# Filler matmuls on the tensor engine at the wait points of the layer-0 attention chunk

A Trainium2 kernel in raw Bass, reviewed for correctness before it was run.

## The reference

~~~python
import numpy as np
import jax
import jax.numpy as jnp
def _softmax(x, axis=-1):
    return jax.nn.softmax(x, axis=axis)
def _gelu(x):
    return jax.nn.gelu(x, approximate=True)
def _silu(x):
    return jax.nn.silu(x)
def _sigmoid(x):
    return jax.nn.sigmoid(x)
def _layernorm(x, axis=-1, eps=1e-05):
    m = jnp.mean(x, axis=axis, keepdims=True)
    v = jnp.var(x, axis=axis, keepdims=True)
    return (x - m) / jnp.sqrt(v + eps)
def _scatter_add(tgt, idx, src, axis=0):
    return tgt.at[idx].add(src)
def _segment_sum(src, seg, n):
    return jax.ops.segment_sum(src, seg, n)
kernel_name = 'mk_gnn_preln_d4_gnn_r8_49b0ad'
def setup_inputs(seed: int=0):
    np.random.seed(seed)
    _w = jnp.asarray
    def _rec_inputs():
        import jax
        import jax.numpy as jnp
        _gk = jax.random.key(seed)
        x = -0.000202 + 1 * jax.random.normal(jax.random.fold_in(_gk, 1), (6250, 128), jnp.float32)
        _s = jax.random.randint(jax.random.fold_in(_gk, 2), (100000,), 0, 6250, jnp.int32)
        _d = jax.random.randint(jax.random.fold_in(_gk, 3), (100000,), 0, 6250, jnp.int32)
        _loop = jnp.arange(6250, dtype=jnp.int32)
        src = jnp.concatenate([_s, _d, _loop])
        dst = jnp.concatenate([_d, _s, _loop])
        _o = jnp.argsort(dst, stable=True)
        src = src[_o]
        dst = dst[_o]
        edge_attr_3 = -0.000451519 + 1.00018 * jax.random.normal(jax.random.fold_in(_gk, 12), (206250, 3), jnp.float32)
        edge_weight = jax.random.uniform(jax.random.fold_in(_gk, 14), (206250,), jnp.float32, 0.0, 0.999998)
        return (x, src, dst, edge_attr_3, edge_weight)
    x, src, dst, edge_attr_3, edge_weight = _rec_inputs()
    def _L0_gnn_setup():
        import jax, jax.numpy as jnp
        import numpy as np
        N = 6250
        E = 200000
        IN = 128
        H = 4
        F = 32
        D = H * F
        key = jax.random.key(seed)
        ks = jax.random.split(key, 8)
        return {'x': jax.random.normal(ks[0], (N, IN), jnp.float32), 'src': jax.random.randint(ks[1], (E,), 0, N, jnp.int32), 'dst': jax.random.randint(ks[2], (E,), 0, N, jnp.int32), 'W': jax.random.normal(ks[3], (IN, D), jnp.float32) / np.sqrt(IN).astype(np.float32), 'attn_l': jax.random.normal(ks[4], (H, F), jnp.float32), 'attn_r': jax.random.normal(ks[5], (H, F), jnp.float32), 'bias': jnp.zeros((D,), jnp.float32), 'Wo': jax.random.normal(ks[6], (D, D), jnp.float32) / np.sqrt(D).astype(np.float32), 'bo': jnp.zeros((D,), jnp.float32), 'gamma': jnp.ones((D,), jnp.float32), 'beta': jnp.zeros((D,), jnp.float32)}
    _L0_gnn_all = _L0_gnn_setup()
    _L0_gnn_in = {k: v for k, v in _L0_gnn_all.items() if k in ('W', 'attn_l', 'attn_r', 'bias', 'Wo', 'bo', 'gamma', 'beta')}
    del _L0_gnn_all
    def _L1_gnn_setup():
        import jax, jax.numpy as jnp
        import numpy as np
        N_NODES = 6250
        N_EDGES = 100000
        IN_CH = 128
        OUT_CH = 128
        key = jax.random.key(seed)
        ks = jax.random.split(key, 8)
        x = jax.random.normal(ks[0], (N_NODES, IN_CH), dtype=jnp.float32)
        edge_index = jax.random.randint(ks[1], (2, N_EDGES), 0, N_NODES, dtype=jnp.int64)
        edge_weight = jax.random.uniform(ks[2], (N_EDGES,), dtype=jnp.float32)
        bound = 1.0 / np.sqrt(IN_CH)
        weight = jax.random.uniform(ks[3], (IN_CH, OUT_CH), minval=-bound, maxval=bound, dtype=jnp.float32)
        lin1_w = jax.random.uniform(ks[4], (OUT_CH, IN_CH), minval=-bound, maxval=bound, dtype=jnp.float32)
        lin1_b = jax.random.uniform(ks[5], (OUT_CH,), minval=-bound, maxval=bound, dtype=jnp.float32)
        lin2_w = jax.random.uniform(ks[6], (OUT_CH, IN_CH), minval=-bound, maxval=bound, dtype=jnp.float32)
        lin2_b = jax.random.uniform(ks[7], (OUT_CH,), minval=-bound, maxval=bound, dtype=jnp.float32)
        return {'x': x, 'edge_index': edge_index, 'edge_weight': edge_weight, 'weight': weight, 'lin1_w': lin1_w, 'lin1_b': lin1_b, 'lin2_w': lin2_w, 'lin2_b': lin2_b}
    _L1_gnn_all = _L1_gnn_setup()
    _L1_gnn_in = {k: v for k, v in _L1_gnn_all.items() if k in ('weight', 'lin1_w', 'lin1_b', 'lin2_w', 'lin2_b')}
    del _L1_gnn_all
    def _L2_gnn_setup():
        import jax, jax.numpy as jnp
        import numpy as np
        N = 6250
        E = 100000
        MUL = 32
        NB = 8
        R_MAX = 1.0
        AVG = 16.0
        SQ3 = 3.0 ** 0.5
        def _radial_embedding(r):
            x = jnp.clip(r / R_MAX, 0.0, 1.0)
            centers = jnp.arange(NB, dtype=jnp.float32) / (NB - 1)
            sigma = 1.0 / (NB - 1)
            emb = jnp.exp(-0.5 * ((x[:, None] - centers[None, :]) / sigma) ** 2)
            emb = emb * NB ** 0.5 * (r <= R_MAX).astype(jnp.float32)[:, None]
            return emb
        key = jax.random.key(seed)
        k = jax.random.split(key, 12)
        inp = {'node_feats': jax.random.normal(k[0], (N, 4 * MUL), dtype=jnp.float32), 'edge_vec': jax.random.normal(k[1], (E, 3), dtype=jnp.float32), 'edge_length': jax.random.uniform(k[2], (E,), dtype=jnp.float32), 'senders': jax.random.randint(k[3], (E,), 0, N, dtype=jnp.int32), 'receivers': jax.random.randint(k[4], (E,), 0, N, dtype=jnp.int32), 'num_nodes': N, 'W_up0': jax.random.normal(k[5], (MUL, MUL), dtype=jnp.float32), 'W_up1': jax.random.normal(k[6], (MUL, MUL), dtype=jnp.float32), 'mlp_w0': jax.random.normal(k[7], (NB, 64), dtype=jnp.float32) / NB ** 0.5, 'mlp_b0': jnp.zeros((64,), dtype=jnp.float32), 'mlp_w1': jax.random.normal(k[8], (64, 64), dtype=jnp.float32) / 8.0, 'mlp_b1': jnp.zeros((64,), dtype=jnp.float32), 'mlp_w2': jax.random.normal(k[9], (64, 4 * MUL), dtype=jnp.float32) / 8.0, 'mlp_b2': jnp.zeros((4 * MUL,), dtype=jnp.float32), 'W_out0': jax.random.normal(k[10], (2 * MUL, MUL), dtype=jnp.float32), 'W_out1': jax.random.normal(k[11], (2 * MUL, MUL), dtype=jnp.float32)}
        return inp
    _L2_gnn_all = _L2_gnn_setup()
    _L2_gnn_in = {k: v for k, v in _L2_gnn_all.items() if k in ('W_up0', 'W_up1', 'mlp_w0', 'mlp_b0', 'mlp_w1', 'mlp_b1', 'mlp_w2', 'mlp_b2', 'W_out0', 'W_out1')}
    del _L2_gnn_all
    def _L3_gnn_setup():
        import jax, jax.numpy as jnp
        import numpy as np
        N_NODES = 12500
        N_EDGES = 200000
        D = 128
        LN_EPS = 1e-05
        key = jax.random.key(seed)
        k_x, k_e, k_w, k_b = jax.random.split(key, 4)
        x = jax.random.normal(k_x, (N_NODES, D), dtype=jnp.float32)
        edge_index = jax.random.randint(k_e, (2, N_EDGES), 0, N_NODES, dtype=jnp.int32)
        W = jax.random.normal(k_w, (D, D), dtype=jnp.float32) / np.sqrt(D)
        bias = jax.random.normal(k_b, (D,), dtype=jnp.float32) * 0.02
        ln_gamma = jnp.ones((D,), dtype=jnp.float32)
        ln_beta = jnp.zeros((D,), dtype=jnp.float32)
        return {'x': x, 'edge_index': edge_index, 'W': W, 'bias': bias, 'ln_gamma': ln_gamma, 'ln_beta': ln_beta}
    _L3_gnn_all = _L3_gnn_setup()
    _L3_gnn_in = {k: v for k, v in _L3_gnn_all.items() if k in ('W', 'bias', 'ln_gamma', 'ln_beta')}
    del _L3_gnn_all
    return {'x': x, 'src': src, 'dst': dst, 'edge_attr_3': edge_attr_3, 'edge_weight': edge_weight, 'L0_gnn_W': _L0_gnn_in['W'], 'L0_gnn_attn_l': _L0_gnn_in['attn_l'], 'L0_gnn_attn_r': _L0_gnn_in['attn_r'], 'L0_gnn_bias': _L0_gnn_in['bias'], 'L0_gnn_Wo': _L0_gnn_in['Wo'], 'L0_gnn_bo': _L0_gnn_in['bo'], 'L0_gnn_gamma': _L0_gnn_in['gamma'], 'L0_gnn_beta': _L0_gnn_in['beta'], 'L1_gnn_weight': _L1_gnn_in['weight'], 'L1_gnn_lin1_w': _L1_gnn_in['lin1_w'], 'L1_gnn_lin1_b': _L1_gnn_in['lin1_b'], 'L1_gnn_lin2_w': _L1_gnn_in['lin2_w'], 'L1_gnn_lin2_b': _L1_gnn_in['lin2_b'], 'L2_gnn_W_up0': _L2_gnn_in['W_up0'], 'L2_gnn_W_up1': _L2_gnn_in['W_up1'], 'L2_gnn_mlp_w0': _L2_gnn_in['mlp_w0'], 'L2_gnn_mlp_b0': _L2_gnn_in['mlp_b0'], 'L2_gnn_mlp_w1': _L2_gnn_in['mlp_w1'], 'L2_gnn_mlp_b1': _L2_gnn_in['mlp_b1'], 'L2_gnn_mlp_w2': _L2_gnn_in['mlp_w2'], 'L2_gnn_mlp_b2': _L2_gnn_in['mlp_b2'], 'L2_gnn_W_out0': _L2_gnn_in['W_out0'], 'L2_gnn_W_out1': _L2_gnn_in['W_out1'], 'L3_gnn_W': _L3_gnn_in['W'], 'L3_gnn_bias': _L3_gnn_in['bias'], 'L3_gnn_ln_gamma': _L3_gnn_in['ln_gamma'], 'L3_gnn_ln_beta': _L3_gnn_in['ln_beta']}
def reference(x, src, dst, edge_attr_3, edge_weight, L0_gnn_W, L0_gnn_attn_l, L0_gnn_attn_r, L0_gnn_bias, L0_gnn_Wo, L0_gnn_bo, L0_gnn_gamma, L0_gnn_beta, L1_gnn_weight, L1_gnn_lin1_w, L1_gnn_lin1_b, L1_gnn_lin2_w, L1_gnn_lin2_b, L2_gnn_W_up0, L2_gnn_W_up1, L2_gnn_mlp_w0, L2_gnn_mlp_b0, L2_gnn_mlp_w1, L2_gnn_mlp_b1, L2_gnn_mlp_w2, L2_gnn_mlp_b2, L2_gnn_W_out0, L2_gnn_W_out1, L3_gnn_W, L3_gnn_bias, L3_gnn_ln_gamma, L3_gnn_ln_beta):
    import jax
    import jax.numpy as jnp
    def _L0_gnn_ref(x, src, dst, W, attn_l, attn_r, bias, Wo, bo, gamma, beta):
        import jax, jax.numpy as jnp
        import numpy as np
        N = 6250
        E = 200000
        IN = 128
        H = 4
        F = 32
        D = H * F
        h = (x @ W).reshape(-1, H, F)
        el = (h * attn_l).sum(-1)
        er = (h * attn_r).sum(-1)
        e = jax.nn.leaky_relu(el[src] + er[dst], 0.2)
        emax = jax.ops.segment_max(e, dst, num_segments=N)
        ee = jnp.exp(e - emax[dst])
        denom = jax.ops.segment_sum(ee, dst, num_segments=N)
        alpha = ee / denom[dst]
        msg = h[src] * alpha[:, :, None]
        rst = jax.ops.segment_sum(msg, dst, num_segments=N)
        out = rst.reshape(-1, D) + bias
        out = out @ Wo + bo
        mean = out.mean(0)
        var = out.var(0)
        return (out - mean) / jnp.sqrt(var + 1e-05) * gamma + beta
    def _L1_gnn_ref(x, edge_index, edge_weight, weight, lin1_w, lin1_b, lin2_w, lin2_b):
        import jax, jax.numpy as jnp
        import numpy as np
        N_NODES = 6250
        N_EDGES = 100000
        IN_CH = 128
        OUT_CH = 128
        num_nodes = x.shape[0]
        row, col = (edge_index[0], edge_index[1])
        ew = jnp.where(row == col, jnp.zeros((), x.dtype), edge_weight)
        h = x @ weight
        deg = jax.ops.segment_sum(ew, row, num_segments=num_nodes)
        h_j = ew[:, None] * h[col]
        aggr_out = jax.ops.segment_sum(h_j, row, num_segments=num_nodes)
        out = deg[:, None] * (x @ lin1_w.T + lin1_b) + aggr_out + (x @ lin2_w.T + lin2_b)
        return out
    def _L2_gnn_ref(node_feats, edge_vec, edge_length, senders, receivers, num_nodes, W_up0, W_up1, mlp_w0, mlp_b0, mlp_w1, mlp_b1, mlp_w2, mlp_b2, W_out0, W_out1):
        import jax, jax.numpy as jnp
        import numpy as np
        N = 6250
        E = 100000
        MUL = 32
        NB = 8
        R_MAX = 1.0
        AVG = 16.0
        SQ3 = 3.0 ** 0.5
        def _radial_embedding(r):
            x = jnp.clip(r / R_MAX, 0.0, 1.0)
            centers = jnp.arange(NB, dtype=jnp.float32) / (NB - 1)
            sigma = 1.0 / (NB - 1)
            emb = jnp.exp(-0.5 * ((x[:, None] - centers[None, :]) / sigma) ** 2)
            emb = emb * NB ** 0.5 * (r <= R_MAX).astype(jnp.float32)[:, None]
            return emb
        f32 = jnp.float32
        rhat = edge_vec / (jnp.linalg.norm(edge_vec, axis=-1, keepdims=True) + 1e-12)
        Y1 = SQ3 * rhat
        emb = _radial_embedding(edge_length)
        h = jax.nn.silu(emb @ mlp_w0 + mlp_b0)
        h = jax.nn.silu(h @ mlp_w1 + mlp_b1)
        w = (h @ mlp_w2 + mlp_b2).reshape(-1, 4, MUL)
        s = node_feats[:, :MUL]
        v = node_feats[:, MUL:].reshape(-1, MUL, 3)
        xs = s @ W_up0 / f32(MUL) ** 0.5
        xv = jnp.einsum('nmc,mk->nkc', v, W_up1) / f32(MUL) ** 0.5
        ss = xs[senders]
        vv = xv[senders]
        m0 = w[:, 0] * ss
        m1 = w[:, 1][:, :, None] * ss[:, :, None] * Y1[:, None, :]
        m2 = w[:, 2][:, :, None] * vv
        m3 = w[:, 3] * (jnp.einsum('emc,ec->em', vv, Y1) / SQ3)
        mid_s = jnp.concatenate([m0, m3], axis=1)
        mid_v = jnp.concatenate([m1, m2], axis=1)
        msg_s = jax.ops.segment_sum(mid_s, receivers, num_segments=num_nodes)
        msg_v = jax.ops.segment_sum(mid_v, receivers, num_segments=num_nodes)
        out_s = msg_s @ W_out0 / f32(2 * MUL) ** 0.5
        out_v = jnp.einsum('nmc,mk->nkc', msg_v, W_out1) / f32(2 * MUL) ** 0.5
        out = jnp.concatenate([out_s, out_v.reshape(-1, 3 * MUL)], axis=1)
        return out / max(AVG, 1e-08)
    def _L3_gnn_ref(x, edge_index, W, bias, ln_gamma, ln_beta):
        import jax, jax.numpy as jnp
        import numpy as np
        N_NODES = 12500
        N_EDGES = 200000
        D = 128
        LN_EPS = 1e-05
        N = x.shape[0]
        h = x @ W
        loops = jnp.arange(N, dtype=edge_index.dtype)
        src = jnp.concatenate([edge_index[0], loops])
        dst = jnp.concatenate([edge_index[1], loops])
        deg = jax.ops.segment_sum(jnp.ones_like(src, dtype=h.dtype), dst, num_segments=N)
        dinv = jnp.where(deg > 0, jax.lax.rsqrt(deg), 0.0)
        norm = dinv[src] * dinv[dst]
        agg = jax.ops.segment_sum(h[src] * norm[:, None], dst, num_segments=N)
        agg = agg + bias
        mu = jnp.mean(agg, axis=-1, keepdims=True)
        var = jnp.mean(jnp.square(agg - mu), axis=-1, keepdims=True)
        y = (agg - mu) * jax.lax.rsqrt(var + LN_EPS) * ln_gamma + ln_beta
        y = jax.nn.relu(y)
        return y + x
    edge_index = jnp.stack([src, dst])
    h = jnp.maximum(_layernorm(x, axis=-1), 0.0)
    x = x + _L0_gnn_ref(h, src, dst, L0_gnn_W, L0_gnn_attn_l, L0_gnn_attn_r, L0_gnn_bias, L0_gnn_Wo, L0_gnn_bo, L0_gnn_gamma, L0_gnn_beta)
    h = jnp.maximum(_layernorm(x, axis=-1), 0.0)
    x = x + _L1_gnn_ref(h, edge_index, edge_weight, L1_gnn_weight, L1_gnn_lin1_w, L1_gnn_lin1_b, L1_gnn_lin2_w, L1_gnn_lin2_b)
    h = jnp.maximum(_layernorm(x, axis=-1), 0.0)
    x = x + _L2_gnn_ref(h, edge_attr_3, edge_weight, src, dst, 6250, L2_gnn_W_up0, L2_gnn_W_up1, L2_gnn_mlp_w0, L2_gnn_mlp_b0, L2_gnn_mlp_w1, L2_gnn_mlp_b1, L2_gnn_mlp_w2, L2_gnn_mlp_b2, L2_gnn_W_out0, L2_gnn_W_out1)
    h = jnp.maximum(_layernorm(x, axis=-1), 0.0)
    x = x + _L3_gnn_ref(h, edge_index, L3_gnn_W, L3_gnn_bias, L3_gnn_ln_gamma, L3_gnn_ln_beta)
    return x
_drawn_inputs = setup_inputs
def setup_inputs(seed=0):
    import zlib
    import numpy as np
    out = dict(_drawn_inputs(seed))
    spreads = {'L0_gnn_bias': (0.0, 0.8),
     'L0_gnn_bo': (0.0, 0.8),
     'L0_gnn_gamma': (1.0, 0.2),
     'L0_gnn_beta': (0.0, 0.1),
     'L2_gnn_mlp_b0': (0.0, 0.8),
     'L2_gnn_mlp_b1': (0.0, 0.8),
     'L2_gnn_mlp_b2': (0.0, 0.8),
     'L3_gnn_ln_gamma': (1.0, 0.6),
     'L3_gnn_ln_beta': (0.0, 0.8)}
    factors = {'edge_attr_3': 6.726,
     'L1_gnn_lin2_b': 8.0,
     'L2_gnn_W_up0': 3.086,
     'L2_gnn_W_out0': 3.59,
     'L3_gnn_bias': 8.0}
    for name, (base, spread) in spreads.items():
        noise = np.random.default_rng([zlib.crc32(name.encode()), seed]).standard_normal(out[name].shape)
        drawn = base * np.exp(spread * noise) if base else spread * noise
        out[name] = jnp.asarray(drawn.astype(out[name].dtype))
    for name, factor in factors.items():
        out[name] = (out[name] * factor).astype(out[name].dtype)
    return out
~~~

## The kernel before

This version passed the check below.

Parts that the change does not touch are left out, as marked.

~~~python
import concourse.bass as bass
from concourse import mybir
from contextlib import ExitStack
import numpy as np
F32, BF16, I32 = mybir.dt.float32, mybir.dt.bfloat16, mybir.dt.int32
ALU = mybir.AluOpType
ACT = mybir.ActivationFunctionType
AX = mybir.AxisListType.X
P = 128
N = 6250
E = 206250
C = 128
H, F = 4, 32
NB = 8
HID = 64
TN = (N + P - 1) // P
NPAD = (TN + 1) * P
TG = 7
U = 4
B0 = 32
PIECE = 8
T = 51 * B0
GROUPS = T // U
EDGE_GROUPS = -(-E // (P * U))
LOOP = -(-E // (P * U * 2))
BATCHES = -(-E // (P * B0))
W0 = 2 * H + C
W1 = C + 1
COPIES = U
BIG = 1e30
EPS = 1e-5
CI, CJ, CT, CP, CR, CN, C1, CO, CZ, CEND = 0, 128, 256, 384, 385, 386, 387, 388, 516, 645
MARKS = 6 * P
TP = 102
HEADW = B0 + 1
ROWM = 4 * H * HEADW + 4 * B0
RB = 4 * 2 * NB
# ... lines 38 to 84 left out
def build(nc, a, out):
    ctx = ExitStack()
    def dram(name, shape, dt=F32):
        return nc.dram_tensor(name, shape, dt, kind="Internal").ap()
# ... lines 89 to 99 left out
    with ctx:
# ... lines 101 to 107 left out
        def alloc(stack):
            def sb(name, shape, dt=F32):
                return stack.enter_context(nc.sbuf_tensor(name, shape, dt))
            def ps(name, shape, dt=F32):
                return stack.enter_context(nc.psum_tensor(name, shape, dt))
            def one_sem(name):
                used_sems.append(stack.enter_context(nc.semaphore(name)))
# ... lines 115 to 119 left out
        def pool_sems(name, n):
            return [ctx.enter_context(nc.semaphore(f"{name}{i}")) for i in range(n)]
# ... lines 122 to 124 left out
        K = sb("K", [P, CEND])
        X = sb("X", [P, TN, C])
        HN = sb("HN", [P, NPAD])
        ACC = sb("ACC", [P, 2, NPAD])
        SRC = sb("SRC", [P, T])
        REL = sb("REL", [P, T])
        DINV = sb("DINV", [P, TN])
        D0 = sb("D0", [1, T], I32)
        ident = K[:, CI:CJ]
        lane = K[:, CJ:CT]
        def nodes(table, width):
# ... lines 136 to 148 left out
        def node_stage(L, width, table, load, n_load, prepare, ones=0, extra=None, scale=None, clear=False):
            with ExitStack() as st:
                sb, ps, sem = alloc(st)
                hn = HN[:, 0:TN * C].rearrange("p (t c) -> p t c", t=TN)
                TAB = sb(f"TAB{L}", [P, TN, width + ones])
                sq = TAB[:, :, 0:C]
                WT = sb(f"WT{L}", [P, width])
                WX = sb(f"WX{L}", [P, 2 * C])
# ... lines 157 to 166 left out
                with nc.Block() as block:
# ... lines 168 to 222 left out
                    def _(pe):
                        with pe.Fori(0, steps) as g:
                            pe.wait_ge(s_rows, g + 1)
                            for i in range(TG):
                                last = nc.tensor.transpose(psT[:, i, :], turn[:, i, :], ident)
                            last.then_inc(s_t, 1)
                            pe.wait_ge(s_ht, g + 1)
                            for i in range(TG):
                                if extra is None:
                                    last = nc.tensor.matmul(psM[:, i, 0:width], turned[:, i, :], WT[:, :], start=True, stop=True)
                                else:
                                    nc.tensor.matmul(psM[:, i, 0:C], turned[:, i, :], WT[:, :], start=True, stop=True)
                                    nc.tensor.matmul(psM[:, i, C:2 * C], turned[:, i, :], WX[:, 0:C], start=True, stop=True)
                                    last = nc.tensor.matmul(psT[:, i, :], turned[:, i, :], WX[:, C:2 * C], start=True, stop=True)
                            last.then_inc(s_prod, 1)
                            pe.wait_ge(s_done, g + 1)
# ... lines 239 to 249 left out
        with staged:
            sb, ps, sem = alloc(staged)
            TT = T // TP
# ... lines 253 to 350 left out
        with ExitStack() as st:
            sb, ps, sem = alloc(st)
            R0 = H * B0
            R = 3
# ... lines 355 to 382 left out
            psE = ps("psE0", [P, 512])
            psS = ps("psS0", [R0, 512])
            psB = ps("psB0", [P, 512])
            psP = ps("psAlpha0", [P, 512])
# ... lines 387 to 398 left out
            with nc.Block() as block:
# ... lines 400 to 432 left out
                def _(pool):
                    def gather(n, g, r, tiles=B0):
                        pool.wait_ge(s_index[r], 16 * g + 16)
                        pool.nop(nofuse=True)
                        for k in range(tiles):
                            nc.gpsimd.indirect_dma_start(
# ... lines 439 to 460 left out
                @block.vector
                def _(dve):
                    link = Chain(dve, s_chain)
                    dve.wait_ge(s_marked, 64)
                    nc.vector.memset(ACC[:, 0, :], 0.0)
                    nc.vector.memset(tailM[:, :, :], -BIG)
                    nc.vector.memset(headM[:, :, :], -BIG)
                    nc.vector.memset(runS[:, :, :], 0.0)
                    nc.vector.memset(tailS[:, :, :], 0.0)
                    link(nc.vector.memset(headS[:, :, :], 0.0))
                    dve.sem_inc(s_batch, R)
                    dve.sem_inc(s_free, 4)
                    dve.sem_inc(s_ready, 1)
                    def chunk(n, g, r, s, between=lambda first, end: None, tiles=B0):
                        cuts, keep, inF, inL, onF, onL = (marks[:, r, i * P:(i + 1) * P] for i in range(6))
                        cuts1 = marks[:, r, 1:P + 1]
                        cutF, keepF, cutB, keepB = (rowm[:, r, i * wide:(i + 1) * wide] for i in range(4))
                        linkF, joinF, linkB, joinB = (rowm[:, r, 4 * wide + i * B0:4 * wide + (i + 1) * B0].unsqueeze(1).to_broadcast([1, H, B0])
                                                      for i in range(4))
                        half = B0 // 2
                        one_hots(hots[s][:, 0:half, :], 2 * n)
                        between(0, 2)
                        one_hots(hots[s][:, half:B0, :], 2 * n + 1).then_inc(s_hot, 1)
                        between(2, 8)
                        dve.wait_ge(s_turned, n * pieces + pieces)
                        dve.wait_ge(s_rows[r], 16 * B0 * g + 16 * tiles)
                        link(nc.vector.tensor_tensor(score[:, :, :], rows[:, r, :, C:C + H].rearrange("p t h -> p h t"),
                                                     psE[:, 0:R0].rearrange("p (t h) -> p h t", t=B0), ALU.add))
                        nc.vector.scalar_tensor_tensor(score[:, :, :], score[:, :, :], 0.2, score[:, :, :], ALU.mult, ALU.max).then_inc(s_score, 1)
                        between(8, 11)
                        dve.wait_ge(s_scoreR, n + 1)
                        dve.wait_ge(s_marks[r], 16 * H * g + 16 * H)
                        link(nc.vector.tensor_tensor_scan(low[:, :], cuts, psS[:, 0:P], -BIG, ALU.add, ALU.max))
                        nc.vector.tensor_tensor_scan(top[:, ::-1], cuts1[:, ::-1], low[:, ::-1], -BIG, ALU.add, ALU.max).then_inc(s_low, 1)
                        between(11, 13)
                        dve.wait_ge(s_tail, n + 1)
                        dve.wait_ge(s_rowm[r], 16 * g + 16)
                        nc.vector.tensor_copy(tailM[:, :, 1:HEADW], psB[0:1, 0:R0].rearrange("o (h t) -> o h t", h=H))
                        link(nc.vector.tensor_copy(headM[:, :, 0:B0], psB[0:1, R0:2 * R0].rearrange("o (h t) -> o h t", h=H)))
                        nc.vector.tensor_tensor_scan(flatten(runM[:, :, :]), cutF, flatten(tailM[:, :, :]), -BIG, ALU.add, ALU.max)
                        link(nc.vector.tensor_tensor_scan(flatten(backM[:, :, :])[:, ::-1], cutB[:, ::-1], flatten(headM[:, :, :])[:, ::-1], -BIG, ALU.add, ALU.max))
                        nc.vector.tensor_tensor(carryM[:, 0, :, :], runM[:, :, 0:B0], linkF, ALU.add)
                        nc.vector.tensor_tensor(carryM[:, 1, :, :], backM[:, :, 1:HEADW], linkB, ALU.add).then_inc(s_carry, 1)
                        dve.wait_ge(s_carry, n + 1)
                        nc.vector.tensor_copy(tailM[:, :, 0:1], runM[:, :, B0:HEADW])
                        link(nc.vector.tensor_tensor(peak[:, :], carryM[:, 0, :, 0:1].rearrange("o h t -> o (h t)"), backM[:, :, 0:1].rearrange("o h t -> o (h t)"), ALU.max))
                        nc.vector.tensor_tensor(decay[:, :], carryM[:, 0, :, 0:1].rearrange("o h t -> o (h t)"), peak[:, :], ALU.subtract).then_inc(s_peak, 1)
                        between(13, 15)
                        dve.wait_ge(s_carryC, n + 1)
                        link(nc.vector.tensor_copy(colsM[:, :], psB[:, 256:258]))
                        link(nc.vector.scalar_tensor_tensor(top[:, :], inF, colsM[:, 0:1], top[:, :], ALU.add, ALU.max))
                        link(nc.vector.scalar_tensor_tensor(top[:, :], inL, colsM[:, 1:2], top[:, :], ALU.add, ALU.max))
                        nc.vector.tensor_tensor(weight[:, :], psS[:, 0:P], top[:, :], ALU.subtract).then_inc(s_shift, 1)
                        between(15, 18)
                        dve.wait_ge(s_exp, n + 1)
                        link(nc.vector.tensor_tensor_scan(low[:, :], keep, weight[:, :], 0.0, ALU.mult, ALU.add))
                        nc.vector.tensor_tensor_scan(whole[:, ::-1], cuts1[:, ::-1], low[:, ::-1], -BIG, ALU.add, ALU.max).then_inc(s_lowS, 1)
                        dve.wait_ge(s_decay, n + 1)
                        link(nc.vector.tensor_tensor(tailS[:, :, 0:1].rearrange("o h t -> o (h t)"), runS[:, :, B0:HEADW].rearrange("o h t -> o (h t)"), decay[:, :], ALU.mult))
                        between(18, 20)
                        dve.wait_ge(s_tailS, n + 1)
                        nc.vector.tensor_copy(tailS[:, :, 1:HEADW], psB[0:1, 0:R0].rearrange("o (h t) -> o h t", h=H))
                        link(nc.vector.tensor_copy(headS[:, :, 0:B0], psB[0:1, R0:2 * R0].rearrange("o (h t) -> o h t", h=H)))
                        nc.vector.tensor_tensor_scan(flatten(runS[:, :, :]), keepF, flatten(tailS[:, :, :]), 0.0, ALU.mult, ALU.add)
                        link(nc.vector.tensor_tensor_scan(flatten(backS[:, :, :])[:, ::-1], keepB[:, ::-1], flatten(headS[:, :, :])[:, ::-1], 0.0, ALU.mult, ALU.add))
                        nc.vector.tensor_tensor(carryS[:, 0, :, :], runS[:, :, 0:B0], joinF, ALU.mult)
                        nc.vector.tensor_tensor(carryS[:, 1, :, :], backS[:, :, 1:HEADW], joinB, ALU.mult)
                        link(nc.vector.tensor_tensor(share[:, :], tailS[:, :, 0:1].rearrange("o h t -> o (h t)"), backS[:, :, 0:1].rearrange("o h t -> o (h t)"), ALU.add))
                        link(nc.vector.reciprocal(share[:, :], share[:, :]))
                        link(nc.vector.tensor_tensor(share[:, :], share[:, :], tailS[:, :, 0:1].rearrange("o h t -> o (h t)"), ALU.mult))
                        nc.vector.tensor_copy(spread[:, :, :], share[:, :].unsqueeze(2).to_broadcast([1, H, F])).then_inc(s_share, 1)
                        between(20, 23)
                        dve.wait_ge(s_cols, n + 1)
                        link(nc.vector.tensor_copy(colsS[:, :], psB[:, 258:260]))
                        nc.vector.tensor_copy(fadeC[:, s:s + 1], psB[:, 260:261])
                        link(nc.vector.scalar_tensor_tensor(whole[:, :], onF, colsS[:, 0:1], whole[:, :], ALU.mult, ALU.add))
                        link(nc.vector.scalar_tensor_tensor(whole[:, :], onL, colsS[:, 1:2], whole[:, :], ALU.mult, ALU.add))
                        link(nc.vector.reciprocal(whole[:, :], whole[:, :]))
                        nc.vector.tensor_tensor(weight[:, :], weight[:, :], whole[:, :], ALU.mult).then_inc(s_alpha, 1)
                        between(23, B0)
                        dve.wait_ge(s_alphaT, n + 1)
                        for part in range(2):
                            own = rows[:, r, part * half:(part + 1) * half, 0:C].rearrange("p t (h f) -> p t h f", h=H)
                            alpha = psP[:, 0:R0].rearrange("p (h t) -> p t h", h=H)[:, part * half:(part + 1) * half, :]
                            nc.vector.tensor_tensor(own, own, alpha.unsqueeze(3).to_broadcast([P, half, H, F]), ALU.mult).then_inc(s_msg, 1)
                    def add(n, s, first, end):
                        for k in range(first, end):
                            if k % U == 0:
                                add.firsts = windows(dve, n * B0 + k)
                            at = add.firsts[k % U]
                            if k == 0:
                                node = ACC[:, 0, bass.ds(at, 1)]
                                link(nc.vector.tensor_scalar(node, node, fadeC[:, s:s + 1], None, ALU.mult))
                            dve.wait_ge(s_sum, n * B0 + (k + 1))
                            own = ACC[:, 0, bass.ds(at, P)]
                            nc.vector.tensor_tensor(own, own, psA[:, k % 4, 0:P], ALU.add).then_inc(s_free, 1)
                            dve.wait_ge(s_free, n * B0 + (k + 5))
                        if end == B0:
                            dve.sem_inc(s_batch, 1)
                    def step(n, g, r, s, tiles=B0):
                        chunk(n + 1, g if r < R - 1 else g + 1, (r + 1) % R, 1 - s, lambda first, end: add(n, s, first, end), tiles)
                    links = 20
                    chunk(0, 0, 0, 0)
                    rounds = (last - 1) // (2 * R)
                    with dve.Fori(0, rounds) as g:
                        link.loop(g, 2 * R * links)
                        for j in range(2 * R):
                            step(2 * R * g + j, 2 * g + j // R, j % R, j % 2)
                    link.end(rounds)
                    for n in range(rounds * 2 * R, last):
                        step(n, n // R, n % R, n % 2, tail_tiles if n == last - 1 else B0)
                    add(last, last % 2, 0, tail_tiles)
                @block.tensor
                def _(pe):
                    pe.wait_ge(s_ready, 1)
                    def chunk(n, g, r, s, between=lambda first, end: None):
                        pe.wait_ge(s_erw[r], 16 * B0 * g + 16 * B0)
                        for q in range(pieces):
                            pe.wait_ge(s_hotT, n * pieces + (q + 1))
                            for k in range(q * PIECE, (q + 1) * PIECE):
                                done = nc.tensor.matmul(psE[:, k * H:(k + 1) * H], hotT[:, q % 2, k % PIECE, :], er[:, r, k, :], start=True, stop=True)
                            done.then_inc(s_turned, 1)
                            between(2 * q, 2 * q + 2)
                        pe.wait_ge(s_score, n + 1)
                        pe.nop(nofuse=True)
                        nc.tensor.transpose(psS[:, 0:P], score[:, :, :].rearrange("p h t -> p (h t)"), ident).then_inc(s_scoreR, 1)
                        between(8, 11)
                        pe.wait_ge(s_low, n + 1)
                        pe.nop(nofuse=True)
                        nc.tensor.transpose(psB[0:1, 0:R0], low[:, P - 1:P], ident)
                        nc.tensor.transpose(psB[0:1, R0:2 * R0], top[:, 0:1], ident).then_inc(s_tail, 1)
                        between(11, 13)
                        pe.wait_ge(s_carry, n + 1)
                        pe.nop(nofuse=True)
                        for i in range(2):
                            done = nc.tensor.transpose(psB[:, 256 + i:257 + i], carryM[:, i, :, :].rearrange("o h t -> o (h t)"), ident[0:1, 0:1])
                        done.then_inc(s_carryC, 1)
                        between(13, 18)
                        pe.wait_ge(s_lowS, n + 1)
                        pe.nop(nofuse=True)
                        nc.tensor.transpose(psB[0:1, 0:R0], low[:, P - 1:P], ident)
                        nc.tensor.transpose(psB[0:1, R0:2 * R0], whole[:, 0:1], ident).then_inc(s_tailS, 1)
                        between(18, 20)
                        pe.wait_ge(s_share, n + 1)
                        pe.nop(nofuse=True)
                        for i in range(2):
                            nc.tensor.transpose(psB[:, 258 + i:259 + i], carryS[:, i, :, :].rearrange("o h t -> o (h t)"), ident[0:1, 0:1])
                        nc.tensor.transpose(psB[:, 260:261], spread[:, :, :].rearrange("o h f -> o (h f)"), ident[0:1, 0:1]).then_inc(s_cols, 1)
                        between(20, 23)
                        pe.wait_ge(s_alpha, n + 1)
                        pe.nop(nofuse=True)
                        nc.tensor.transpose(psP[:, 0:R0], weight[:, :], ident).then_inc(s_alphaT, 1)
                        between(23, B0)
                    def sums(n, r, s, first, end):
                        for k in range(first, end):
                            if k % (B0 // 2) == 0:
                                pe.wait_ge(s_msg, 2 * n + (1 + k // (B0 // 2)))
                            pe.wait_ge(s_free, n * B0 + (k + 1))
                            nc.tensor.matmul(psA[:, k % 4, 0:P], rows[:, r, k, 0:C], hots[s][:, k, :], start=True, stop=True).then_inc(s_sum, 1)
                    def step(n, g, r, s):
                        chunk(n + 1, g if r < R - 1 else g + 1, (r + 1) % R, 1 - s, lambda first, end: sums(n, r, s, first, end))
                    chunk(0, 0, 0, 0)
                    rounds = (last - 1) // (2 * R)
                    with pe.Fori(0, rounds) as g:
                        for j in range(2 * R):
                            step(2 * R * g + j, 2 * g + j // R, j % R, j % 2)
                    for n in range(rounds * 2 * R, last):
                        step(n, n // R, n % R, n % 2)
                    sums(last, last % R, last % 2, 0, tail_tiles)
        with ExitStack() as st:
            sb, ps, sem = alloc(st)
            wo = sb("wo", [P, C])
            cols = sb("cols0", [P, 4])
            stat = sb("stat0", [P, 4])
            stage = sb("stage0", [P, TG * C])
            psP = ps("psP0", [P, 2, 512])
            psT = ps("psT_f0", [P, 8, C])
            (s_in, s_chain, s_rst, s_proj, s_o, s_free, s_var, s_sqrt, s_root, s_stage, s_turn, s_added) = (sem(n + "_f0") for n in (
                "s_in", "s_chain", "s_rst", "s_proj", "s_o", "s_free", "s_var", "s_sqrt", "s_root", "s_stage", "s_turn", "s_added"))
            CH0 = 400
            with nc.Block() as block:
                @block.sync
                def _(sp):
                    sp.dma_start(wo[:, :], a["L0_gnn_Wo"]).then_inc(s_in, 16)
                    for i, name in enumerate(("bias", "bo", "gamma", "beta")):
                        sp.dma_start(cols[:, i:i + 1], a["L0_gnn_" + name].unsqueeze(1)).then_inc(s_in, 16)
                    sp.wait_ge(s_in, 16 * 5)
                @block.vector
                def _(dve):
                    link = Chain(dve, s_chain)
                    sums, total = ACC[:, 0, :], ACC[:, 1, :]
                    dve.wait_ge(s_in, 16 * 5)
                    nc.vector.tensor_scalar(sums, sums, cols[:, 0:1], None, ALU.add).then_inc(s_rst, 1)
                    with dve.Fori(0, NPAD // CH0 // 2) as g:
                        for s in range(2):
                            dve.wait_ge(s_proj, 2 * g + (s + 1))
                            nc.vector.tensor_scalar(HN[:, bass.ds((2 * g + s) * CH0, CH0)], psP[:, s, 0:CH0], cols[:, 1:2], None, ALU.add).then_inc(s_o, 1)
                    dve.wait_ge(s_o, NPAD // CH0)
                    o = HN[:, 0:N]
                    link(nc.vector.reduce_sum(stat[:, 0:1], o, axis=AX))
                    link(nc.vector.tensor_scalar(stat[:, 0:1], stat[:, 0:1], 1.0 / N, None, ALU.mult))
                    link(nc.vector.tensor_scalar(HN[:, :], HN[:, :], stat[:, 0:1], None, ALU.subtract))
                    link(nc.vector.tensor_tensor(total[:, 0:N], o, o, ALU.mult))
                    link(nc.vector.reduce_sum(stat[:, 1:2], total[:, 0:N], axis=AX))
                    nc.vector.tensor_scalar(stat[:, 1:2], stat[:, 1:2], 1.0 / N, EPS, ALU.mult, ALU.add).then_inc(s_var, 1)
                    dve.wait_ge(s_sqrt, 1)
                    link(nc.vector.reciprocal(stat[:, 1:2], stat[:, 1:2]))
                    link(nc.vector.tensor_tensor(stat[:, 2:3], stat[:, 1:2], cols[:, 2:3], ALU.mult))
                    dve.sem_inc(s_root, 1)
                    with dve.Fori(0, TN // TG) as g:
                        dve.wait_ge(s_turn, g + 1)
                        nc.vector.tensor_tensor(X[:, bass.ds(g * TG, TG), :], X[:, bass.ds(g * TG, TG), :], psT[:, 0:TG, :], ALU.add).then_inc(s_added, 1)
                @block.scalar
                def _(act):
                    act.wait_ge(s_var, 1)
                    nc.scalar.activation(stat[:, 1:2], stat[:, 1:2], ACT.Sqrt).then_inc(s_sqrt, 1)
                    act.wait_ge(s_root, 1)
                    with act.Fori(0, TN // TG) as g:
                        nc.scalar.activation(stage[:, :], HN[:, bass.ds(g * TG * C, TG * C)], ACT.Identity, bias=cols[:, 3:4], scale=stat[:, 2:3]).then_inc(s_stage, 1)
                        act.wait_ge(s_turn, g + 1)
                @block.tensor
                def _(pe):
                    pe.wait_ge(s_rst, 1)
                    with pe.Fori(0, NPAD // CH0 // 2) as g:
                        for s in range(2):
                            nc.tensor.matmul(psP[:, s, 0:CH0], wo[:, :], ACC[:, 0, bass.ds((2 * g + s) * CH0, CH0)], start=True, stop=True).then_inc(s_proj, 1)
                        pe.wait_ge(s_o, 2 * g + 2)
                    with pe.Fori(0, TN // TG) as g:
                        pe.wait_ge(s_stage, g + 1)
                        for i in range(TG):
                            last = nc.tensor.transpose(psT[:, i, :], stage[:, i * C:(i + 1) * C], ident)
                        last.then_inc(s_turn, 1)
                        pe.wait_ge(s_added, g + 1)
        clear_semaphores()
        LIN = ACC[:, :, :].rearrange("p b n -> p (b n)")[:, 0:TN * 2 * C].rearrange("p (t c) -> p t c", t=TN)
        def load1(sp, WT, WX, s_w):
            sp.dma_start(WT[:, :], a["L1_gnn_weight"]).then_inc(s_w, 16)
            sp.dma_start(WX[:, 0:C], a["L1_gnn_lin1_w"]).then_inc(s_w, 16)
            sp.dma_start(WX[:, C:2 * C], a["L1_gnn_lin2_w"]).then_inc(s_w, 16)
        node_stage(1, C, table1, load1, 3, lambda link, WT, WX: None, ones=1, extra=LIN)
        with ExitStack() as st:
            sb, ps, sem = alloc(st)
            R = 4
            weight = sb("weight1", [P, T])
            dst_i = sb("dst_i1", [P, T], I32)
            other = sb("other1", [P, T])
            srow = sb("srow1", [P, R, U, P])
            win = sb("win1", [P, R, U, W1])
            same = sb("same1", [P, 2, U, P])
            part_i = sb("part_i1", [P, T], I32)
            low_f = sb("low_f1", [P, T])
            high_f = sb("high_f1", [P, T])
            hotB = sb("hotB1", [P, 2, U, P], BF16)
            hotA = sb("hotA1", [P, 2, U, TN], BF16)
            hotW = sb("hotW1", [P, 2, U, P])
            mix = sb("mix1", [P, 2, U, P])
            before = sb("before1", [P, U, P])
            later = sb("later1", [P, U])
            place = sb("place1", [P, U])
            index = sb("index1", [P, 2, U], I32)
            sums = sb("sumrows1", [P, 2, U, W1])
            psX = ps("psX1", [P, 2, U, P])
            psV = ps("psV1", [P, 2, U, 2 * P])
            psD = ps("psD1", [P, 512])
            radius = sb("radius1", [RB, 2 * P])
# ... lines 726 to 734 left out
            with nc.Block() as block:
# ... lines 736 to 843 left out
                def _(pe):
                    def step(n, g, r):
# ... lines 846 to 848 left out
                            for u in range(U):
                                last = nc.tensor.matmul(psX[:, s, u, :], hotW[:, s, u, :], same[:, s, u, :], start=True, stop=True)
                            pe.wait_ge(s_node, n + 1)
                            for u in range(U):
                                last = nc.tensor.matmul(psD[:, 0:TN], hotB[:, s, u, :], hotA[:, s, u, :], start=False, stop=False, skip_group_check=True)
                            last.then_inc(s_mix, 1)
                            pe.wait_ge(s_win[r], 16 * U * g + 16 * U)
                            pe.wait_ge(s_mixed, n + 1)
                            pe.wait_ge(s_done, n + (R - 1))
                            for u in range(U):
                                last = nc.tensor.matmul(psV[:, s, u, 0:W1], mix[:, s, u, :], win[:, r, u, :], start=True, stop=True)
                            last.then_inc(s_rows, 1)
                    ring(pe, EDGE_GROUPS, R, step)
                @block.gpsimd
                def _(pool):
                    def step(n, g, r):
# ... lines 865 to 867 left out
                            for u in range(U):
                                wait_over(pool, s_added[u], 16 * n)
                                pool.nop(nofuse=True)
                                nc.gpsimd.indirect_dma_start(
                                    out=sums1[u][:, :], in_=sums[:, s, u, :], in_offset=None, compute_op=ALU.add,
# ... lines 873 to 915 left out
        def prepare2(link, WT, WX):
            link(nc.vector.tensor_scalar(WT[:, :], WX[:, 0:C], float(F ** -0.5), None, ALU.mult))
        node_stage(2, C, table2, load2, 4, prepare2, clear=True)
        with ExitStack() as st:
            sb, ps, sem = alloc(st)
# ... lines 921 to 934 left out
            R = 4
# ... lines 936 to 946 left out
            psW = ps("psW2", [P, 2, U, P])
            psS = ps("psS2", [P, 4, 2, 2 * P])
            (s_in, s_chain, s_root, s_sq, s_begin, s_h0, s_h1, s_h1p, s_h2, s_hot, s_w, s_mid, s_sum, s_free, s_dot, s_dot3, s_q1, s_set) = (sem(n + "_e2") for n in (
                "s_in", "s_chain", "s_root", "s_sq", "s_begin", "s_h0", "s_h1", "s_h1p", "s_h2", "s_hot", "s_w", "s_mid", "s_sum", "s_free", "s_dot", "s_dot3", "s_q1", "s_set"))
            s_rows = gathered2
            s_index, s_base = (sem(n, R) for n in ("s_index_e2", "s_base_e2"))
            with nc.Block() as block:
# ... lines 954 to 975 left out
                def _(pool):
                    def gather(n, g, r):
                        pool.wait_ge(s_index[r], 16 * g + 16)
                        pool.nop(nofuse=True)
                        for u in range(U):
                            nc.gpsimd.indirect_dma_start(
# ... lines 982 to 997 left out
                def _(dve):
# ... lines 999 to 1027 left out
                    def add(n, firsts, u):
                        if firsts is not None:
                            dve.wait_ge(s_sum, n * U + (u + 1))
                            dve.wait_ge(s_free, n * U + (u + 4))
                            own = ACC[:, :, bass.ds(firsts[u], P)]
                            nc.vector.tensor_tensor(own, own, psS[:, u, :, 0:P], ALU.add).then_inc(s_free, 1)
                    def messages(n, g, r, before=None):
                        s = r % 2
# ... lines 1036 to 1072 left out
                def _(pe):
                    def radial(n, g, r, between=(lambda: None, lambda: None)):
                        pe.wait_ge(s_base[r], 16 * g + 16)
                        nc.tensor.matmul(psA[:, 0, :], w0[:, :], base[:, r, :], start=True, stop=True).then_inc(s_h0, 1)
                        between[0]()
                        pe.wait_ge(s_h1, n + 1)
                        nc.tensor.matmul(psA[:, 1, :], w1[:, :], h1[:, :], start=True, stop=True).then_inc(s_h1p, 1)
                        between[1]()
                        pe.wait_ge(s_h2, n + 1)
                        for u in range(U):
                            nc.tensor.matmul(psW[:, r % 2, u, :], h2[:, r % 2, (u % 2) * P:(u % 2 + 1) * P], w2[:, u // 2, :], start=True, stop=False)
                            done = nc.tensor.matmul(psW[:, r % 2, u, :], three[:, :], b2row[:, :], start=False, stop=True)
                        done.then_inc(s_w, 1)
                    def sums(n, r, tiles):
                        for u in tiles:
                            pe.wait_ge(s_free, n * U + (u + 1))
                            for b in range(2):
                                done = nc.tensor.matmul(psS[:, u, b, 0:P], mid[:, r % 2, u, b * C:(b + 1) * C], hot[:, r % 2, u, :], start=True, stop=True)
                            done.then_inc(s_sum, 1)
                    def step(n, g, r):
# ... lines 1093 to 1102 left out
        def finish(L, load, n_load, prepare):
            with ExitStack() as st:
                sb, ps, sem = alloc(st)
                WA = sb(f"WA{L}", [P, 2, C])
# ... lines 1107 to 1111 left out
                with nc.Block() as block:
# ... lines 1113 to 1132 left out
                    def _(pe):
                        pe.wait_ge(s_ready, 1)
                        with pe.Fori(0, TN // TG) as g:
                            for b in range(2):
                                cols = bass.ds(g * (TG * C) + b * (TG * C // 2), TG * C // 2)
                                nc.tensor.matmul(psP[:, b, 0:TG * C // 2], WA[:, 0, :], ACC[:, 0, cols], start=True, stop=False)
                                last = nc.tensor.matmul(psP[:, b, 0:TG * C // 2], WA[:, 1, :], ACC[:, 1, cols], start=False, stop=True)
                            last.then_inc(s_proj, 1)
                            pe.wait_ge(s_stage, g + 1)
                            for i in range(TG):
                                last = nc.tensor.transpose(psT[:, i, :], stage[:, i * C:(i + 1) * C], ident)
                            last.then_inc(s_turn, 1)
                            pe.wait_ge(s_added, g + 1)
# ... lines 1146 to 1168 left out
        with ExitStack() as st:
            sb, ps, sem = alloc(st)
            R = 4
# ... lines 1172 to 1174 left out
            hot = sb("hot3", [P, 2, U, P])
            psS = ps("psS3", [P, 4, 512])
            s_chain, s_hot, s_sum, s_free, s_done = (sem(n + "_e3") for n in ("s_chain", "s_hot", "s_sum", "s_free", "s_done"))
            s_rows = gathered3
            s_index = sem("s_index_e3", R)
            with nc.Block() as block:
# ... lines 1181 to 1189 left out
                def _(pool):
                    def gather(n, g, r):
                        pool.wait_ge(s_index[r], 16 * g + 16)
                        pool.nop(nofuse=True)
                        for u in range(U):
                            nc.gpsimd.indirect_dma_start(
# ... lines 1196 to 1201 left out
                def _(dve):
# ... lines 1203 to 1207 left out
                    def add(n, g, r):
# ... lines 1209 to 1211 left out
                        for u in range(U):
                            dve.wait_ge(s_sum, n * U + (u + 1))
                            own = ACC[:, 0, bass.ds(firsts[u], P)]
                            nc.vector.tensor_tensor(own, own, psS[:, u, 0:P], ALU.add).then_inc(s_free, 1)
                            dve.wait_ge(s_free, n * U + (u + 5))
                        dve.sem_inc(s_done, 1)
                    ring(dve, EDGE_GROUPS, R, add)
                @block.tensor
                def _(pe):
                    def sums(n, g, r):
                        pe.wait_ge(s_hot, n + 1)
                        pe.wait_ge(s_rows[r], 16 * U * g + 16 * U)
                        for u in range(U):
                            pe.wait_ge(s_free, n * U + (u + 1))
                            nc.tensor.matmul(psS[:, u, 0:P], rows[:, r, u, :], hot[:, r % 2, u, :], start=True, stop=True).then_inc(s_sum, 1)
                    ring(pe, EDGE_GROUPS, R, sums)
        with ExitStack() as st:
            sb, ps, sem = alloc(st)
            own = sb("own3", [P, TN, C])
            AGG = ACC[:, 1, 0:TN * C].rearrange("p (t c) -> p t c", t=TN)
# ... lines 1232 to 1239 left out
            with nc.Block() as block:
# ... lines 1241 to 1254 left out
                def _(pe):
                    with pe.Fori(0, TN // TG) as g:
                        pe.wait_ge(s_stage, g + 1)
                        for i in range(TG):
                            done = nc.tensor.transpose(psT[:, i, :], stage[:, i * C:(i + 1) * C], ident)
                        done.then_inc(s_turn, 1)
                        pe.wait_ge(s_added, g + 1)
# ... lines 1262 to 1298 left out
_OUT = ((N, C), "float32")
def kernel(**inputs):
# ... lines 1301 to 1322 left out
    a = {k[3:]: nc.dram_tensor(k, v.shape, mybir.dt.from_np(v.dtype), kind="ExternalInput").ap() for k, v in arrays.items()}
    out = nc.dram_tensor("out", _OUT[0], F32, kind="ExternalOutput").ap()
# ... lines 1325 to 1328 left out
~~~

## The change

The tensor engine spends much of each layer-0 chunk waiting for vector and scalar work, and its clock falls back to the slow rate when it idles. A small helper, `keep_busy`, issues one fp32 matmul of constant data just before each of the six long waits in `chunk`, so the array stays active. The result goes to columns of `psS` that nothing reads, so no spare PSUM is needed and the numbers stay the same.

~~~diff
--- before.py
+++ after.py
@@ -572,42 +572,50 @@
                     add(last, last % 2, 0, tail_tiles)
                 @block.tensor
                 def _(pe):
                     pe.wait_ge(s_ready, 1)
+                    def keep_busy():
+                        nc.tensor.matmul(psS[:, P:4 * P], ident, K[:, 0:3 * P], start=True, stop=True)
                     def chunk(n, g, r, s, between=lambda first, end: None):
                         pe.wait_ge(s_erw[r], 16 * B0 * g + 16 * B0)
                         for q in range(pieces):
                             pe.wait_ge(s_hotT, n * pieces + (q + 1))
                             for k in range(q * PIECE, (q + 1) * PIECE):
                                 done = nc.tensor.matmul(psE[:, k * H:(k + 1) * H], hotT[:, q % 2, k % PIECE, :], er[:, r, k, :], start=True, stop=True)
                             done.then_inc(s_turned, 1)
                             between(2 * q, 2 * q + 2)
+                        keep_busy()
                         pe.wait_ge(s_score, n + 1)
                         pe.nop(nofuse=True)
                         nc.tensor.transpose(psS[:, 0:P], score[:, :, :].rearrange("p h t -> p (h t)"), ident).then_inc(s_scoreR, 1)
                         between(8, 11)
+                        keep_busy()
                         pe.wait_ge(s_low, n + 1)
                         pe.nop(nofuse=True)
                         nc.tensor.transpose(psB[0:1, 0:R0], low[:, P - 1:P], ident)
                         nc.tensor.transpose(psB[0:1, R0:2 * R0], top[:, 0:1], ident).then_inc(s_tail, 1)
                         between(11, 13)
+                        keep_busy()
                         pe.wait_ge(s_carry, n + 1)
                         pe.nop(nofuse=True)
                         for i in range(2):
                             done = nc.tensor.transpose(psB[:, 256 + i:257 + i], carryM[:, i, :, :].rearrange("o h t -> o (h t)"), ident[0:1, 0:1])
                         done.then_inc(s_carryC, 1)
                         between(13, 18)
+                        keep_busy()
                         pe.wait_ge(s_lowS, n + 1)
                         pe.nop(nofuse=True)
                         nc.tensor.transpose(psB[0:1, 0:R0], low[:, P - 1:P], ident)
                         nc.tensor.transpose(psB[0:1, R0:2 * R0], whole[:, 0:1], ident).then_inc(s_tailS, 1)
                         between(18, 20)
+                        keep_busy()
                         pe.wait_ge(s_share, n + 1)
                         pe.nop(nofuse=True)
                         for i in range(2):
                             nc.tensor.transpose(psB[:, 258 + i:259 + i], carryS[:, i, :, :].rearrange("o h t -> o (h t)"), ident[0:1, 0:1])
                         nc.tensor.transpose(psB[:, 260:261], spread[:, :, :].rearrange("o h f -> o (h f)"), ident[0:1, 0:1]).then_inc(s_cols, 1)
                         between(20, 23)
+                        keep_busy()
                         pe.wait_ge(s_alpha, n + 1)
                         pe.nop(nofuse=True)
                         nc.tensor.transpose(psP[:, 0:R0], weight[:, :], ident).then_inc(s_alphaT, 1)
                         between(23, B0)
~~~

## The check

The check is the build for the chip, then a run in the instruction-level simulator with its race detector on. The run must end, and the outputs must be finite and agree with the reference within bounds. The ways it can end:

A. it passes
B. a data race: two accesses to the same memory (SBUF, PSUM or DRAM) that nothing orders, a PSUM bank conflict among them
C. a semaphore race: a wait that different increments can meet, or an increment or clear that is not ordered with a wait and can change what the wait sees
D. deadlock or hang: instructions wait on each other for ever, whether the build finds the cycle, the simulator stops, or the run times out
E. NaN or inf turns up in an output or on the way
F. wrong values: finite, but they differ from the reference by more than the check allows
G. a read of memory that was never written or still holds another tile's data, or an access out of bounds
H. the build refuses the kernel: no space, an operand or instruction that the hardware rules do not allow, or a check of the builder such as low-precision accumulation
I. the chip stops the program with an error

## The review, before the run

**Operands and shape.** `R0 = H * B0 = 128`, so `psS` is [128, 512] fp32, exactly one 2 KiB bank. `keep_busy` writes `psS[:, P:4 * P]`, which is 384 columns inside that bank and within the 512-column limit. The stationary operand is `ident`. The moving operand `K[:, 0:3 * P]` covers the constant blocks up to `CP = 384`. `ident` is already used by an earlier stage, and PE starts only after `s_ready`. No build refusal or bad read is apparent here.

**Values.** The live data is `psS[:, 0:P]`, and the filler columns do not overlap it. `start=True` clears written-bits over the bank but leaves the data alone. Nothing accumulates in `psS`, because each use is one transpose. The old kernel already places several `start=True` results side by side in `psE`. Wrong values from lost accumulation are ruled out.

**Semaphores.** The helper neither waits nor increments, so every count (`s_scoreR`, `s_low`, `s_carryC`, `s_lowS` and the rest) is unchanged. No new cycle arises, and the ring counts in `sums` are untouched.

**PSUM bank ordering, the main risk.** The Trainium skill's page "PSUM — Partial Sum Buffer" says a TensorE write and a VectorE access to the same bank and 32-partition quadrant at once collide, even at disjoint columns. Both sides here span all 128 partitions. The question is therefore whether each filler is ordered against the DVE reads of `psS`. There are two:
- the scan into `low` over `psS[:, 0:P]`, after `dve.wait_ge(s_scoreR, n + 1)`;
- `tensor_tensor(weight[:, :], psS[:, 0:P], top[:, :], ALU.subtract)`, after `s_carryC`.

The six fillers in turn:
1. **Before `s_score`:** the previous chunk's `s_alpha` wait follows both old reads, and this chunk's reads wait for a later PE transpose. Safe.
2. **Before `s_low`:** PE has issued the transpose that raises `s_scoreR`, which releases the first scan. PE reaches the filler without waiting for that scan; only the following `s_low` wait covers it. **Unordered.**
3. **Before `s_carry`:** `s_low` comes after the first scan. The second read waits for `s_carryC`, raised by later in-order PE transposes. Safe.
4. **Before `s_lowS`:** PE has raised `s_carryC`, so DVE may run the `weight` subtraction. The wait that covers it, `s_lowS`, comes after the filler. **Unordered.**
5. **Before `s_share`:** `s_lowS` follows the subtraction through `s_shift` and `s_exp`. Safe.
6. **Before `s_alpha`:** same ordering as 5. Safe.

**Can `between` close fillers 2 and 4?**
- In the prologue `chunk(0, 0, 0, 0)`, `between` does nothing. Filler 2 directly follows the transpose, so no wait separates it from the scan.
- In the loop, `sums(8, 11)` needs at most `s_free >= n*B0 + 11`. With the initial 4, that is adds 0 to 6, all done by DVE before it waits on `s_scoreR`.
- `sums(13, 18)` needs at most `n*B0 + 18`, that is adds 0 to 13. DVE does add 13 in `between(13, 15)`, before the subtraction.
- `s_msg` for the second half belongs to the previous chunk and is already raised.

None of these waits orders the filler after a `psS` read.

**Timing.** Filler 2 starts as the semaphore wakes DVE, and it streams 384 fp32 columns while the scan reads the same bank. Real overlap is likely as well as a missing ordering.

**Other banks.** `psA` uses four slots, each written in `0:P` and handed over by `s_sum` and `s_free`. `psB` is handed back to PE at `s_carry`, `s_lowS`, `s_share` and `s_alpha` before each rewrite. The old kernel is careful about whole banks here; the filler is the exception. Successive fillers overwrite the same columns, but PE writes land in order.

The least trusted place is the filler between the `s_scoreR` transpose and `pe.wait_ge(s_low, n + 1)`, followed by the one before `s_lowS`. A pass would require the race check to compare only byte ranges and ignore banks.

Chances: A 9%, B 86%, C 1%, D 1%, E 0.5%, F 0.5%, G 0.5%, H 1%, I 0.5%.

Forecast: B

## The result

The version failed with a data race.

~~~text
PsumBankConflict: PSUM bank conflict (core 0): DVE READ(psS0) and the earlier PE WRITE(psS0) both use PSUM bank 1, partitions 0-31, and nothing orders them: the earlier instruction is PE instruction #133 and engine DVE is only synchronized with PE instructions through #132. Two engines may not access one 2048-byte PSUM bank within the same 32-partition quadrant at the same time, reads included and whether or not their bytes overlap (here partitions 0-127 on PE and 0-127 on DVE): the bank is one single-ported RAM per partition and the hardware does not arbitrate. On trn2 the NEFF runs to completion and NRT reports TRAINIUM_NC_ERROR_TYPE_PSUM_COLLISION (NRT_EXEC_COMPLETED_WITH_ERR, code 1004), a colliding read can return corrupted data and a colliding Activation or DVE write is mostly dropped; measured for every pairing of a PE write, an Activation read or write and a DVE read or write in one block, clean across quadrants and across banks. Order the two with a semaphore wait, or put them on different banks. (neuron-cc's scheduler fences such pairs, in a pass concourse does not run; Tile serializes the accesses to each PSUM bank.)
Prior Instruction I-7452 :  PE Matmult out=[dt.float32@psS0_set+128:[[512, 128], [1, 384]]] in=[dt.float32@K_set:[[645, 128], [1, 384]], dt.float32@K_set:[[645, 128], [1, 128]]] start_tensor_calc=True stop_tensor_calc=True tile_size=(128, 128) tile_position=(0, 0) 
Current Instruction I-3201 : DVE TensorScalarPtr wait:S[s_marks_e00]>=64 out=[dt.float32@low0_set:[[128, 128], [1, 128]]] in=[dt.float32@ACC_set+10496:[[12800, 128], [1, 128]], -1000000000000000000000000000000, dt.float32@psS0_set:[[512, 128], [1, 128]]] op0=AluOpType.add reverse0=False op1=AluOpType.max reverse1=False apply_transpose=False is_tensor_scalar_addr=False is_scalar_tensor_tensor=True is_tensor_tensor_scan=True negate_second_output=False  update:S[s_chain_e0]++1
~~~

## The repair

A later version passed the same check. Against the failing version:

~~~diff
--- before.py
+++ after.py
@@ -568,27 +568,28 @@
                             step(2 * R * g + j, 2 * g + j // R, j % R, j % 2)
                     link.end(rounds)
                     for n in range(rounds * 2 * R, last):
                         step(n, n // R, n % R, n % 2, tail_tiles if n == last - 1 else B0)
                     add(last, last % 2, 0, tail_tiles)
                 @block.tensor
                 def _(pe):
                     pe.wait_ge(s_ready, 1)
                     def keep_busy():
-                        nc.tensor.matmul(psS[:, P:4 * P], ident, K[:, 0:3 * P], start=True, stop=True)
+                        nc.tensor.matmul(psP[:, P:4 * P], ident, K[:, 0:3 * P], start=True, stop=True)
                     def chunk(n, g, r, s, between=lambda first, end: None):
                         pe.wait_ge(s_erw[r], 16 * B0 * g + 16 * B0)
                         for q in range(pieces):
                             pe.wait_ge(s_hotT, n * pieces + (q + 1))
                             for k in range(q * PIECE, (q + 1) * PIECE):
                                 done = nc.tensor.matmul(psE[:, k * H:(k + 1) * H], hotT[:, q % 2, k % PIECE, :], er[:, r, k, :], start=True, stop=True)
                             done.then_inc(s_turned, 1)
                             between(2 * q, 2 * q + 2)
+                        wait_over(pe, s_msg, 2 * n)
                         keep_busy()
                         pe.wait_ge(s_score, n + 1)
                         pe.nop(nofuse=True)
                         nc.tensor.transpose(psS[:, 0:P], score[:, :, :].rearrange("p h t -> p (h t)"), ident).then_inc(s_scoreR, 1)
                         between(8, 11)
                         keep_busy()
                         pe.wait_ge(s_low, n + 1)
                         pe.nop(nofuse=True)
                         nc.tensor.transpose(psB[0:1, 0:R0], low[:, P - 1:P], ident)
~~~

## Which parts matter

Each of these was run through the same check:

- only the part of the repair at lines 577 to 577 (from `nc.tensor.matmul(psS[:, P:4 * P], ident, K[:, 0:3 * P], start=True, st`) of the failing version: passed the check
- only the part of the repair at lines 586 to 586 (from `keep_busy()`) of the failing version: failed with a data race, as before

## Why

**The cause.** `keep_busy` writes `psS[:, P:4 * P]`. `psS` is [128, 512] fp32, one full bank, and its first 128 columns are what DVE reads. The columns differ, but the bank and the partitions are the same. The check orders accesses by bank and 32-partition quadrant, as its message says ("whether or not their bytes overlap").

**The event order.** PE issues the transpose into `psS[:, 0:P]` with `.then_inc(s_scoreR, 1)`, then `between(8, 11)`, then the second `keep_busy()`, and only then `pe.wait_ge(s_low, n + 1)`. DVE runs `between(8, 11)`, waits on `s_scoreR` and `s_marks[r]`, and starts `tensor_tensor_scan(low[:, :], cuts, psS[:, 0:P], ...)`. That scan precedes the increment of `s_low`, so nothing holds the filler back until the scan has finished, and nothing holds the scan until the filler has.

The message matches. The current instruction is the scan into `low0_set` with add and max. The prior one is a PE matmult of 384 columns from offset 128 of `psS0_set`, fed by `K_set`. DVE is synchronized through #132 and the filler is #133, the very next PE instruction.

The message also tells the trip. The scan carries `wait:S[s_marks_e00]>=64`, which by `16 * H * g + 16 * H` is slot `r` = 0 with `g` = 0; every later chunk in slot 0 waits for 128 or more. So it is `chunk(0, 0, 0, 0)`, where the filler follows the transpose directly. By the code a `step` has the same gap: DVE's `add` has waited for sums 8 to 10, and the filler follows sum 10.

By the code, the filler before `pe.wait_ge(s_lowS, n + 1)` has the same fault against the `weight` subtraction, which DVE may start once `s_carryC` is raised. No run shown reports that pair.

**The repair.** The runs of parts decide. Changing only line 577, `psS` to `psP`, passed. Adding only the `wait_over(pe, s_msg, 2 * n)` line failed as before, because it comes before the transpose and leaves the filler in the bank being read.

The move is a cure, not a silencing. `psP` is also [P, 512] with live data in `0:R0`, 128 columns. Within a chunk it is written by the `s_alphaT` transpose after all six fillers, and DVE reads it only after `s_alphaT`. The next filler on PE is the first one of the following chunk.

Before that filler, `sums` for the finished chunk, number n, has run k = 0 to 7. At k = 7 it waits for `s_free >= n*B0 + 8`. With the initial 4, that needs adds 0 to 3 of chunk n, and DVE makes them after both products that read `psP`. So the existing `s_free` wait already orders the filler after those reads.

The added `wait_over` line appears to state the same order explicitly, through the two `s_msg` increments per chunk. The check does not need it, and the printed code gives no case where it would. Its definition is left out, so its exact effect is not settled.

**Not settled.** No run shows whether the fillers keep the clock up or save time.

## On a chip

By the Trainium skill, page "PSUM — Partial Sum Buffer", a TensorE write and a VectorE read that overlap in one bank and quadrant raise `PSUM_COLLISION`, end the run with status 1004 and can return wrong data to the reader, even at disjoint columns. The harm is therefore real wherever the two overlap in time. That they do here is likely, since the scan and the filler become ready at about the same point, but no chip run is shown.

## The review in hindsight

The review was right in letter, in place and in mechanism. The deciding step was to take the six fillers one at a time against the two DVE reads of `psS`. For the second it wrote: "PE reaches the filler without waiting for that scan; only the following `s_low` wait covers it." The tool named that pair.

It also checked whether the waits inside `between` could close the gap, with real counts of `s_free` against the initial 4, and found they could not. It did not let disjoint columns settle the matter.

One small looseness: the timing paragraph has the filler starting as the semaphore wakes DVE. That describes the prologue. In a `step`, three sum matmuls stand between the transpose and the filler, and DVE's `add` waits for them before the scan. The forecast does not depend on it. Its second unordered filler, before `s_lowS`, was not confirmed by a separate run.

## What to carry to other kernels

When adding a dummy or scratch matmul, choose its PSUM bank by who else reads or writes that bank while the matmul can be in flight. Unused columns of a live bank are not free space, because the hazard is per bank and 32-partition quadrant. For each insertion point, ask whether the waits PE has already passed follow every pending access by another engine to that bank, and whether the next such access waits for the filler or a later PE instruction: a filler placed just before a wait is not covered by that wait. Where existing waits already give both orders, a new semaphore may not be needed, as in the one-line repair; check also that the filler overwrites no live data and that its `start=True` meets no open accumulation group in that bank.
